# A change to a kernel

A Trainium2 kernel in raw Bass. Each change is traced through the code before it is run; then its result is given, and at the end why.

## The inputs

From the reference program:

~~~python
kernel_name = 'mk_gnn_resnorm_d2_gnn_r64_12c019'
_drawn_inputs = setup_inputs
def setup_inputs(seed: int=0):
    np.random.seed(seed)
    _w = jnp.asarray
    def _rec_inputs():
        import jax
        import jax.numpy as jnp
        _gk = jax.random.key(seed)
        x = 7.22e-05 + 1 * jax.random.normal(jax.random.fold_in(_gk, 1), (100000, 64), jnp.float32)
        src = jax.random.randint(jax.random.fold_in(_gk, 2), (50000,), 0, 100000, jnp.int32)
        dst = jnp.minimum((100000 * jax.random.uniform(jax.random.fold_in(_gk, 3), (50000,)) ** 2.0).astype(jnp.int32), 99999)
        _o = jnp.argsort(dst, stable=True)
        src = src[_o]
        dst = dst[_o]
        return (x, src, dst)
    x, src, dst = _rec_inputs()
    def _L0_gnn_setup():
        import jax, jax.numpy as jnp
        import numpy as np
        N = 2048
        IN_DIM = 64
        OUT_DIM = 64
        K = 6
        E = N * K
        key = jax.random.key(seed)
        k1, k2, k3, k4 = jax.random.split(key, 4)
        x = jax.random.normal(k1, (N, IN_DIM), dtype=jnp.float32)
        W = jax.random.normal(k2, (2 * IN_DIM, OUT_DIM), dtype=jnp.float32) / np.sqrt(2 * IN_DIM)
        b = jax.random.normal(k3, (OUT_DIM,), dtype=jnp.float32) * 0.01
        tgt = jnp.repeat(jnp.arange(N, dtype=jnp.int32), K)
        src = jax.random.randint(k4, (E,), 0, N, dtype=jnp.int32)
        edge_index = jnp.stack([tgt, src], axis=0)
        return {'x': x, 'W': W, 'b': b, 'edge_index': edge_index}
    _L0_gnn_all = _L0_gnn_setup()
    _L0_gnn_in = {k: v for k, v in _L0_gnn_all.items() if k in ('W', 'b')}
    del _L0_gnn_all
    def _L1_gnn_setup():
        import jax, jax.numpy as jnp
        import numpy as np
        N_NODES = 100000
        N_EDGES = 25000
        N_CHANNELS = 64
        HIDDEN_DIM = 32
        POLY_DEGREE = 5
        DEG_CLAMP = 1000000.0
        key = jax.random.key(seed)
        k1, k2, k3, k4, k5, k6 = jax.random.split(key, 6)
        x = jax.random.normal(k1, (N_NODES, N_CHANNELS), dtype=jnp.float32)
        edge_index = jax.random.randint(k2, (2, N_EDGES), 0, N_NODES, dtype=jnp.int32)
        fan1 = N_CHANNELS + 4
        W1 = jax.random.uniform(k3, (HIDDEN_DIM, fan1), jnp.float32, -1.0, 1.0) / np.sqrt(fan1)
        b1 = jax.random.uniform(k4, (HIDDEN_DIM,), jnp.float32, -1.0, 1.0) / np.sqrt(fan1)
        W2 = jax.random.uniform(k5, (POLY_DEGREE + 1, HIDDEN_DIM), jnp.float32, -1.0, 1.0) / np.sqrt(HIDDEN_DIM)
        b2 = jax.random.uniform(k6, (POLY_DEGREE + 1,), jnp.float32, -1.0, 1.0) / np.sqrt(HIDDEN_DIM)
        return {'x': x, 'edge_index': edge_index, 'W1': W1, 'b1': b1, 'W2': W2, 'b2': b2}
    _L1_gnn_all = _L1_gnn_setup()
    _L1_gnn_in = {k: v for k, v in _L1_gnn_all.items() if k in ('W1', 'b1', 'W2', 'b2')}
    del _L1_gnn_all
    return {'x': x, 'src': src, 'dst': dst, 'L0_gnn_W': _L0_gnn_in['W'], 'L0_gnn_b': _L0_gnn_in['b'], 'L1_gnn_W1': _L1_gnn_in['W1'], 'L1_gnn_b1': _L1_gnn_in['b1'], 'L1_gnn_W2': _L1_gnn_in['W2'], 'L1_gnn_b2': _L1_gnn_in['b2']}
def setup_inputs(seed=0):
    import zlib
    import numpy as np
    out = dict(_drawn_inputs(seed))
    spreads = {}
    factors = {'L0_gnn_b': 8.0}
    for name, (base, spread) in spreads.items():
        noise = np.random.default_rng([zlib.crc32(name.encode()), seed]).standard_normal(out[name].shape)
        drawn = base * np.exp(spread * noise) if base else spread * noise
        out[name] = jnp.asarray(drawn.astype(out[name].dtype))
    for name, factor in factors.items():
        out[name] = (out[name] * factor).astype(out[name].dtype)
    return out
~~~

## The kernel

This version passes the check below. Parts that the changes do not touch are left out, as marked.

~~~python
from contextlib import ExitStack, contextmanager
import concourse.bass as bass
from concourse import mybir
FP32, FP16, BF16 = mybir.dt.float32, mybir.dt.float16, mybir.dt.bfloat16
I32, U32, U8 = mybir.dt.int32, mybir.dt.uint32, mybir.dt.uint8
ALU = mybir.AluOpType
ACT = mybir.ActivationFunctionType
AX = mybir.AxisListType
ds = bass.ds
P = 128
N = 100000
C = 64
# ... lines 13 to 25 left out
NROW = 2 * NP
# ... lines 27 to 30 left out
GT = 4
GPOS = GT * P
NG = 100
NT = NG * GT
NPOS = NG * GPOS
assert E + 2 * GPOS <= NPOS
# ... lines 37 to 43 left out
KN = 8
KD = 10
NCH = NC // KD
NST = 2 * GT + KN
# ... lines 48 to 59 left out
    def sem(name):
        held.append(nc.alloc_semaphore(name))
        return held[-1]
# ... lines 63 to 69 left out
        self.eng, self.sem, self.n = eng, sem, 0
# ... lines 71 to 74 left out
def settle(eng, k, *values):
    for v in values:
        eng.lower_val(v)
    eng.wait_ge(k.begun, 1)
    return values
# ... lines 80 to 82 left out
def build(nc, x, src, dst, W0, b0, W1, b1, W2, b2, out):
# ... lines 84 to 96 left out
    with ExitStack() as keep:
        def sb(name, shape, dt=FP32):
            return keep.enter_context(nc.sbuf_tensor(name, shape, dt))
        k = Names()
        k.ident, k.upper, k.ones = sb("ident", [P, P]), sb("upper", [P, P]), sb("ones", [P, P])
        k.iota = sb("iota", [P, NR], FP16)
        k.D, k.spare = sb("D", [NP, NC]), [sb("last", [P, NC]), sb("idle", [P, NC])]
        k.last, k.idle = (t[0:NP, :] for t in k.spare)
        k.coef, k.eps, k.rounds = sb("coef", [P, 8]), sb("eps", [P, 1]), sb("rounds", [1, 8], I32)
        k.Wd, k.Wb = sb("Wd", [P, C]), sb("Wb", [EXT, 2 * C])
        k.begun, k.late_away = nc.alloc_semaphore("begun"), nc.alloc_semaphore("late_away")
        count_and_place(nc, d, k)
        with nc.sbuf_tensor("cont", [C, NPOS + 16], U8) as cont, ExitStack() as scope:
            def sb(name, shape, dt=FP32):
                return scope.enter_context(nc.sbuf_tensor(name, shape, dt))
# ... lines 112 to 115 left out
            with ExitStack() as mixed:
# ... lines 117 to 119 left out
                with ExitStack() as summed:
                    k.sums_ps = summed.enter_context(nc.psum_tensor("sums", [KN, BANK], FP32))
                    k.M2, k.total = (summed.enter_context(nc.sbuf_tensor(nm, [P, NG + 1, NST], FP32)) for nm in ("M2", "total"))
# ... lines 123 to 133 left out
def count_and_place(nc, d, k):
    with ExitStack() as scope:
        def sb(name, shape, dt=FP32):
            return scope.enter_context(nc.sbuf_tensor(name, shape, dt))
        sem = scope.enter_context(semaphores(nc))
# ... lines 139 to 142 left out
        mask = sb("mask", [P, GPOS])
# ... lines 144 to 150 left out
        both = sb("both", [NP, NC])
        start = sb("start", [NP, 2, NC])
        front = scope.enter_context(ExitStack())
        def sb(name, shape, dt=FP32):
            return front.enter_context(nc.sbuf_tensor(name, shape, dt))
# ... lines 156 to 168 left out
        with (nc.sbuf_tensor("ids", [P, 2, BLK, P], I32) as ids,
# ... lines 170 to 173 left out
            def _(pool):
# ... lines 175 to 182 left out
                link(pool.memset(k.ident[:], 0.0))
                link(pool.affine_select(out=k.ident[:], in_=k.ident[:], compare_op=ALU.not_equal, fill=1.0,
# ... lines 185 to 189 left out
                link(pool.affine_select(out=mask[:], in_=mask[:], compare_op=ALU.is_gt, fill=0.0,
                                        base=GPOS - P, pattern=[[-1, GPOS]], channel_multiplier=1))
# ... lines 192 to 195 left out
                link(pool.tensor_copy(k.Wd[0:C, :], k.ident[0:C, 0:C]))
                pool.wait_ge(weights_in, 5 * 16)
                link(pool.tensor_tensor(k.Wd[C:, :], wa[C:, :], wb[C:, :], ALU.subtract))
# ... lines 199 to 229 left out
            def _(pe):
                pe.wait_ge(const_ready, 1)
                pe.wait_ge(rows_ready, 1)
                for which in range(2):
                    for b in range(BLK):
                        last = pe.transpose(tr_ps[:, which, b * P:(b + 1) * P], rows[:, which, b, :], k.ident[:])
# ... lines 236 to 263 left out
        with ExitStack() as inner:
            isb = lambda name, shape, dt=FP32: inner.enter_context(nc.sbuf_tensor(name, shape, dt))
# ... lines 266 to 268 left out
            far = isb("far", [P, 2, 4, NROW])
# ... lines 270 to 320 left out
            def _(act):
                def dst_rows(i, u):
                    act.wait_ge(dst_ready[u], i)
                    for j in range(4):
                        last = act.activation(far[:, u, j], k.iota[:, 0:NROW], ACT.Abs, scale=-1.0,
# ... lines 326 to 329 left out
                    act.activation(ohd[:, u], far[:, u], ACT.Relu, bias=1.0, scale=-1.0).then_inc(dst_ready[u], 1)
# ... lines 331 to 339 left out
            def _(sp):
                parts = d.rec.rearrange("(p a r) f -> p a (r f)", p=P, r=REC_W)
                sp.wait_ge(init, 3)
                with sp.Fori(0, REC // P // REC_W) as c:
                    done, = settle(sp, k, c)
# ... lines 345 to 372 left out
        with ExitStack() as inner:
            isb = lambda name, shape, dt=FP32: inner.enter_context(nc.sbuf_tensor(name, shape, dt))
            hibc = isb("hibc_f", [P, 2, GPOS])
            hiT = isb("hiT_f", [NP + 1, 2, 2, GPOS], BF16)
# ... lines 377 to 393 left out
            def _(dve):
# ... lines 395 to 433 left out
                dve.tensor_scalar(down[:, 1:NP + 1], k.ident[0:NP, 0:NP], -1.0, None, ALU.mult)
# ... lines 435 to 471 left out
            def _(act):
# ... lines 473 to 478 left out
                def steps(i, s):
                    act.wait_ge(added_f[s], i)
                    for j in (2, 3):
                        last = act.activation(ohc[:, s, j], half_iota[:], ACT.Sign, scale=-1.0,
# ... lines 483 to 494 left out
            def _(sp):
                def load(i, s):
                    before, = settle(sp, k, i)
                    sp.wait_ge(hiT_ready[s], before)
                    sp.dma_start(hibc[:, s], d.dst_hi_rows[ds(i * (2 * GPOS) + s * GPOS, GPOS)].partition_broadcast(P)
# ... lines 500 to 507 left out
            def _(pe):
# ... lines 509 to 529 left out
                pe.matmul(down_ps[:], k.ident[0:NP, 0:NP + 1], start[:, 1, 0:QB], start=True, stop=False)
# ... lines 531 to 543 left out
        with ExitStack() as inner:
            isb = lambda name, shape, dt=FP32: inner.enter_context(nc.sbuf_tensor(name, shape, dt))
# ... lines 546 to 609 left out
        with ExitStack() as inner:
            isb = lambda name, shape, dt=FP32: inner.enter_context(nc.sbuf_tensor(name, shape, dt))
            hibc, srcbc = isb("hibc", [P, 2, GPOS]), isb("srcbc", [P, 2, GPOS])
            dist = isb("dist", [NP, 2, GPOS])
            hiT = isb("hiT", [NP, 2, 2, GPOS], BF16)
# ... lines 615 to 620 left out
            eq = isb("eq", [P, 4, GPOS], BF16)
# ... lines 622 to 631 left out
            def _(sp):
                by_column = (d.x.rearrange("(p c) f -> p c f", c=NC), d.x_ext[0:N, :].rearrange("(p c) f -> p c f", c=NC))
                def widen(i, s):
                    before, = settle(sp, k, i * 32)
                    sp.wait_ge(wide_stored[s], before)
                    cols = ds(i * (2 * KN) + s * KN, KN)
                    node_dma(sp, wide_in[s], lambda a, b: wide[a:b, s, :, 0:C], lambda a, b: by_column[0][a:b, cols, :])
                def widened(i, s):
                    again, = settle(sp, k, i + 1)
# ... lines 641 to 643 left out
                def rows(i, s):
                    before, twice = settle(sp, k, i, i * 2)
                    sp.wait_ge(rows_used[s], before)
                    sp.wait_ge(dist_done[s], twice)
                    for to, of in ((hibc, d.hi_rows), (srcbc, d.src_rows)):
                        sp.dma_start(to[:, s], of[ds(i * GPOS + s * (ET // 2 * P), GPOS)].partition_broadcast(P)
# ... lines 650 to 685 left out
            def _(dve):
                def ranks(i, s):
                    dve.wait_ge(rows_in[s], i * 32 + 32)
                    for j in range(4):
                        t, n = ds(i * 4 + s * (ET // 2) + j, 1), (j + 1) * P
                        last = dve.scalar_tensor_tensor(eq[:, j, 0:n], srcbc[:, s, 0:n], recs[:, t, 1],
                                                        mask[:, GPOS - n:GPOS], ALU.is_equal, ALU.mult,
# ... lines 693 to 718 left out
                def turn(i, s, first=False):
# ... lines 720 to 732 left out
                turn(0, 0, first=True)
                turn(0, 1)
                with dve.Fori(1, LAST) as i:
                    for s in range(2):
                        turn(i, s)
                turn(LAST, 0)
# ... lines 739 to 742 left out
            def _(pe):
# ... lines 744 to 748 left out
                for s in range(2):
                    for h in range(2):
                        last = pe.matmul(tps[s][:, h, 0:NR], k.ident[0:NP, 0:NP], start[:, s, h * NR:(h + 1) * NR],
# ... lines 752 to 781 left out
            def _(act):
                def rows(i, s):
# ... lines 784 to 790 left out
                    act.activation(hiT[:, s], dist[:], ACT.Relu, bias=1.0, scale=-1.0).then_inc(hiT_ready[s], 1)
# ... lines 792 to 797 left out
                def factor(i, s):
                    act.wait_ge(wide_in[s], i * 32 + 32)
                    act.wait_ge(nd_ready, 1)
                    act.activation(wide[:, s, :, D_COL:], nd_all[:, ds(i * (2 * KN) + s * KN, KN), :], ACT.Copy
                                   ).then_inc(wide_ready[s], 1)
                def high(s, batches):
                    act.wait_ge(added[s], batches)
                    act.activation(table[:, s, 0], tps[s][:, :, 0:NR], ACT.Copy).then_inc(high_ready[s], 1)
                def low(s, batches):
                    act.wait_ge(low_left[s], batches + 1)
                    act.activation(table[:, s, 1], tps[s][:, :, 0:NR], ACT.Copy).then_inc(table_ready[s], 1)
                for sign in range(2):
                    act.activation(eye[:, sign], k.ident[0:NP, 0:NP], ACT.Copy, scale=1.0 - 2.0 * sign)
                act.activation(lift[:], k.ident[:], ACT.Copy, scale=LIFT).then_inc(lift_ready, 1)
                act.activation(lower[:], k.ones[:, 0:1], ACT.Copy, scale=-LIFT).then_inc(lowered, 1)
# ... lines 813 to 893 left out
def pipeline(eng, groups, ns, *steps):
    most = max(lag for lag, _, _ in steps)
    head = -(-most // ns)
    assert all(last >= groups - 1 - lag for lag, last, _ in steps)
    def period(t, i=None):
        for lag, last, step in steps:
            g = t - lag
            if i is not None:
                step(i + g // ns, g % ns)
            elif 0 <= g <= last:
                step(g // ns, g % ns)
    for t in range(head * ns):
        period(t)
    with eng.Fori(head, groups // ns) as i:
        for s in range(ns):
            period(s, i)
    for t in range(groups, groups + most):
        period(t)
def edge_pass(nc, d, k):
    NS = 4
    LAST = NG - 3
    assert (NG - 2) * GPOS >= E and NG * KN == NC
    with ExitStack() as scope:
        def sb(nm, shape, dt=FP32):
            return scope.enter_context(nc.sbuf_tensor(f"{nm}_M", shape, dt))
        def ps(nm, shape, n=2):
            return [scope.enter_context(nc.psum_tensor(f"{nm}{s}_M", shape, FP32)) for s in range(n)]
        sem = scope.enter_context(semaphores(nc))
        def slots(*names):
            return [[sem(f"{nm}{s}_M") for s in range(NS)] for nm in names]
        ids = sb("ids", [P, NS, GT, 2])
        behind = sb("behind", [P, NS, GT, 1])
        at = sb("at", [P, NS, GT], U32)
        rows = sb("rows", [P, NS, GT, EXTW])
        pair = sb("pair", [P, NS, GT, 2 * C])
        chunk = sb("chunk", [NP, NS, KN, C])
        st = sb("st", [P, NS, 2 * GT + KN, 6])
        delta, both, std, rstd, shift = (sb(nm, [P, NS, NST]) for nm in ("delta", "both", "std", "rstd", "shift"))
        far_a, far_b = sb("far_a", [P, NS, GT]), sb("far_b", [P, NS, GT])
        ends = sb("ends", [P, NS, GT])
        idle_r = sb("idle_r", [NP, NS, KN])
        xT = sb("xT", [EXT, 2, GPOS])
# ... lines 936 to 943 stand in the diff
        ru, tu = sb("c_ru", [P, ROUNDS * 4 * HT]), sb("c_tu", [P, ROUNDS * 4 * HT])
# ... lines 945 to 950 stand in the diff
        far_ab, far_ready, pT_done, pairT_ready = slots("far_ab", "far_ready", "pT_done", "pairT_ready")
        back_done, u_done, small, M2_done, std_done, shift_done = slots(
            "back_done", "u_done", "small", "M2_done", "std_done", "shift_done")
        idle_ready, chunk_summed, far_back, row_ready, row_summed, row_away = slots(
            "idle_ready", "chunk_summed", "far_back", "row_ready", "row_summed", "row_away")
        zeroed, begun, told, d_blank = sem("zeroed_M"), sem("begun_M"), sem("told_M"), sem("d_blank_M")
        dev_done, mch = sem("dev_done_M"), sem("mch_M")
        d_all, d_ready, d_in, d_kept = (sem(f"{nm}_M") for nm in ("d_all", "d_ready", "d_in", "d_kept"))
        block = scope.enter_context(nc.Block())
        FAR_ST, CH_ST = slice(0, GT), slice(2 * GT, NST)
        SMALL = 5
        M2c, total_c = k.M2[0:NP, 0:NG, 2 * GT:], k.total[0:NP, 0:NG, 2 * GT:]
        M2u = k.M2[:, 3:3 + LAST + 1, GT:2 * GT]
        def chunks(kept):
            return kept[:].rearrange("p (g n) -> p g n", n=KN)
        def all_squares(eng):
            for s in range(NS):
                eng.wait_ge(M2_done[s], NG // NS + (1 if s == 0 else 0))
        def two_before(eng, i, s, sems):
            if s >= 2:
                eng.wait_ge(sems[s - 2], i + 1)
            else:
                eng.wait_ge(sems[s - 2 + NS], i)
        def tiles(i, s):
            return ds(i * (NS * GT) + s * GT, GT)
        def columns(i, s):
            return ds(i * (NS * KN) + s * KN, KN)
        def group(kept, i, s):
            return kept[:].rearrange("p g n -> p (g n)")[:, ds(i * (NS * NST) + s * NST, NST)]
        def positions(i, s, more=0):
            return ds(i * (NS * GPOS) + s * GPOS + more, GPOS)
        def records(table, i, s):
            return table[positions(i, s), :].rearrange("(j p) f -> p j f", p=P)
        def three_on(i, s):
            return (i, s + 3) if s + 3 < NS else (i + 1, s + 3 - NS)
        def behind_all(i, s):
            return isinstance(i, int) and i * NS + s == NG
        @block.sync
        def _(sp):
            by_column = d.x.rearrange("(p c) f -> p c f", c=NC)
            def load_ids(i, s):
                if not isinstance(i, int) or i:
                    before, = settle(sp, k, i * NS + (s - NS + 1))
                    sp.wait_ge(told, before)
                else:
                    settle(sp, k)
                with nc.allow_non_contiguous_dma(reason="two ids of each record"):
                    sp.dma_start(ids[:, s], d.rec[positions(i, s, 1), C:EXT].rearrange("(j p) f -> p j f", p=P)
                                 ).then_inc(ids_in[s], 16)
                    sp.dma_start(behind[:, s], d.rec[positions(i, s, 2), C + 1:EXT].rearrange("(j p) f -> p j f", p=P)
# ... lines 1001 to 1007 stand in the diff
                before, = settle(sp, k, i)
                sp.wait_ge(chunk_summed[s], before)
                node_dma(sp, chunk_in[s], lambda a, b: chunk[a:b, s], lambda a, b: by_column[a:b, columns(i, s), :])
            def give(i, s):
                again, = settle(sp, k, i + 1)
                sp.wait_ge(far_back[s], again)
                sp.wait_ge(row_ready[s], again)
                sp.dma_start(records(d.tab[1], i, s), given[:, s]).then_inc(row_away[s], 16)
                sp.dma_start(records(d.tab[0], i, s), given[:, s, :, 0:2 * C]).then_inc(row_away[s], 16)
                sp.dma_start(records(d.own, i, s), given[:, s, :, C:3 * C]).then_inc(row_away[s], 16)
            pipeline(sp, NG, NS, (0, NG - 1, load_ids), (1, NG - 1, load_chunk), (2, LAST, load_x), (8, LAST, give))
            for s in range(NS):
                sp.wait_ge(row_away[s], (LAST // NS + (1 if s <= LAST % NS else 0)) * 48)
        @block.gpsimd
        def _(pool):
            def gather(g):
                i, s = divmod(g, NS)
                pool.wait_ge(ids_ready[s], i + 1)
                if i:
                    pool.wait_ge(zT_done[s], i)
                    pool.wait_ge(far_ready[s], i)
                for j in range(GT):
                    pool.indirect_dma_start(
                        out=rows[:, s, j, :], out_offset=None, in_=d.x_ext,
                        in_offset=bass.IndirectOffsetOnAxis(ap=at[:, s, j:j + 1], axis=0),
                    ).then_inc(gathered[s], 16)
            def factor(t):
                pool.wait_ge(told, t // GT + 1)
# ... lines 1036 to 1044 left out
            for g in range(NG):
                gather(g)
                upto = max(0, (g - 8) * D_GT * 4 // 9)
                for t in range(asked, upto):
                    factor(t)
                asked = max(asked, upto)
            for t in range(asked, EARLY_D):
                factor(t)
            pool.wait_ge(d_all, EARLY_D * 16)
            pool.wait_ge(told, NG)
            with pool.Fori(0, pool.value_load(k.rounds[0:1, 7:8], min_val=1, max_val=(NT - EARLY_D) // D_GT)) as i:
                issued, landed, at_tile = settle(pool, k, i + 1, i * (16 * D_GT) + 16 * D_GT, i * D_GT + EARLY_D)
                pool.tensor_copy(d_at[:], k.to[:, ds(at_tile, D_GT)]).then_inc(d_ready, 1)
                pool.wait_ge(k.begun, 1)
                pool.wait_ge(d_ready, issued)
                for j in range(D_GT):
                    pool.indirect_dma_start(
                        out=d_got[:, j:j + 1], out_offset=None, in_=d.factor,
                        in_offset=bass.IndirectOffsetOnAxis(ap=d_at[:, j:j + 1], axis=0),
                        bounds_check=N - 1, oob_is_err=False,
                    ).then_inc(d_in, 16)
                pool.wait_ge(d_in, landed)
                pool.tensor_copy(k.Ds[:, ds(at_tile, D_GT)], d_got[:]).then_inc(d_kept, 1)
                pool.wait_ge(d_kept, issued)
        @block.tensor
        def _(pe):
            def product(i, s):
                pe.wait_ge(xT_ready[s], i + 1)
# ... lines 1073 to 1091 stand in the diff
                pe.wait_ge(gathered[s], rows_in)
                pe.wait_ge(marked[s], i + 1)
                if s:
                    pe.wait_ge(xT_ready[s - 1], i + 1)
                else:
                    pe.wait_ge(xT_ready[NS - 1], i)
                for j in range(GT):
                    last = pe.transpose(zT[:, j * P:(j + 1) * P], rows[:, s, j, 0:C + 1], k.ident[:])
                last.then_inc(zT_done[s], 1)
            def combine(i, s):
# ... lines 1102 to 1109 stand in the diff
            def sum_chunk(i, s):
                settle(pe, k)
                pe.wait_ge(idle_ready[s], i + 1)
                pe.matmul(k.sums_ps[:], idle_r[:, s], chunk[:, s].rearrange("p a c -> p (a c)"),
                          start=False, stop=True, skip_group_check=True).then_inc(chunk_summed[s], 1)
            def sum_rows(i, s):
                settle(pe, k)
                pe.wait_ge(row_ready[s], i + 1)
                pe.matmul(k.sums_ps[0:GT, 0:GT * C], ends[:, s], row[:, s],
                          start=False, stop=True, skip_group_check=True).then_inc(row_summed[s], 1)
# ... lines 1120 to 1127 stand in the diff
                act.wait_ge(zT_done[s], i + 1)
                two_before(act, i, s, vT_done)
                act.activation(xT[0:C + 1, s % 2], zT[:], ACT.Copy).then_inc(xT_ready[s], 1)
            def follow(i, s):
                act.wait_ge(vT_done[s], i + 1)
                act.activation(k.cont[:, positions(i, s, 1)], vT[s % 2][C:2 * C, :], ACT.Copy).then_inc(cont_ready[s], 1)
            def penalty(i, s):
                act.wait_ge(cont_ready[s], i + 1)
                two_before(act, i, s, max_done)
                act.activation(pen[:, s % 2], k.cont[:, positions(i, s)], ACT.Identity, scale=-NEG, bias=lowest[0:C, :]
                               ).then_inc(pen_ready[s], 1)
            def far(i, s):
                act.wait_ge(marked[s], i + 1)
                act.wait_ge(row_summed[s], i)
                act.activation(ends[:, s], rows[:, s, :, C], ACT.Identity, scale=-1.0, bias=k.ones[:, 0:1])
                act.wait_ge(far_ab[s], i + 1)
                act.wait_ge(pT_done[s], i)
                for j in range(GT):
                    last = act.activation(pair[:, s, j, 0:C], rows[:, s, j, 0:C], ACT.Identity,
                                          scale=far_a[:, s, j:j + 1], bias=far_b[:, s, j:j + 1])
# ... lines 1148 to 1159 stand in the diff
                act.activation(std[:, s], group(k.M2, i, s), ACT.Sqrt, bias=k.eps[:], scale=1.0 / C).then_inc(std_done[s], 1)
            def make_rows(i, s):
                n, b = three_on(i, s)
                act.wait_ge(shift_done[b], n + 1)
# ... lines 1164 to 1170 stand in the diff
            pipeline(act, NG, NS, (4, LAST, follow), (4, LAST, penalty), (4, LAST, far), (3, LAST, turned),
                     (7, LAST, make_rows), (4, LAST, pair_turned), (6, LAST, give_sums), (3, NG, deviation))
            all_squares(act)
            act.activation(chunks(k.dev), M2c, ACT.Sqrt, bias=k.eps[0:NP, :], scale=1.0 / C).then_inc(dev_done, 1)
        @block.vector
        def _(dve):
            dve.memset(k.cont[:, 0:1], 0)
            dve.memset(k.cont[:, (LAST + 1) * GPOS:], 0)
            dve.memset(lowest[:], NEG)
            dve.memset(best[:, NS - 1, GPOS - 1:GPOS], 0.0)
            dve.memset(sums[:, NS - 1, GPOS - 1:GPOS], 0.0)
# ... lines 1182 to 1187 stand in the diff
                dve.wait_ge(ids_in[s], i * 32 + 32)
                dve.wait_ge(gathered[s], i * (GT * 16))
                dve.tensor_copy(at[:, s], ids[:, s, :, 0]).then_inc(ids_ready[s], 1)
            def mark(i, s):
                dve.wait_ge(gathered[s], i * (GT * 16) + GT * 16)
                dve.tensor_tensor(rows[:, s, :, C], ids[:, s, :, 1], behind[:, s, :, 0], ALU.is_equal).then_inc(marked[s], 1)
            def far_factors(i, s):
                dve.wait_ge(shift_done[s], i + 1)
                dve.wait_ge(far_ready[s], i)
                weight = rows[:, s, :, D_COL + 2]
                dve.tensor_tensor(far_a[:, s], rstd[:, s, FAR_ST], weight, ALU.mult)
                dve.tensor_tensor(far_b[:, s], shift[:, s, FAR_ST], weight, ALU.mult).then_inc(far_ab[s], 1)
            def far_moments(i, s):
                dve.tensor_copy(k.nd[:, tiles(i, s), :], rows[:, s, :, D_COL:])
                for j in range(GT):
                    dve.bn_stats(st[:, s, j], rows[:, s, j, 0:C])
                dve.wait_ge(marked[s], i + 1)
# ... lines 1205 to 1213 stand in the diff
                    dve.wait_ge(chunk_in[s], i * 32 + 32)
                for j in range(KN):
                    last = dve.bn_stats(st[0:NP, s, 2 * GT + j], chunk[:, s, j])
# ... lines 1217 to 1225 stand in the diff
                dve.tensor_tensor(both[:, s], st[:, s, :, 2], st[:, s, :, 5], ALU.add).then_inc(small[s], 1)
                dve.wait_ge(shift_done[s], i)
                dve.tensor_tensor(group(k.total, i, s), st[:, s, :, 1], st[:, s, :, 4], ALU.add)
                dve.wait_ge(small[s], i * SMALL + 2)
                dve.scalar_tensor_tensor(delta[:, s], delta[:, s], C / 4.0, delta[:, s], ALU.mult, ALU.mult
                                         ).then_inc(small[s], 1)
                dve.wait_ge(small[s], i * SMALL + 4)
                dve.wait_ge(std_done[s], i)
                dve.tensor_tensor(group(k.M2, i, s), both[:, s], delta[:, s], ALU.add).then_inc(M2_done[s], 1)
            def running_max(i, s):
# ... lines 1236 to 1242 stand in the diff
            def inverse(i, s):
                dve.wait_ge(std_done[s], i + 1)
                dve.reciprocal(rstd[:, s], std[:, s]).then_inc(small[s], 1)
            def running_sum(i, s):
                prev = (s - 1) % NS
                dve.wait_ge(pT_done[s], i + 1)
                dve.wait_ge(cont_ready[s], i + 1)
                dve.wait_ge(back_done[s], i)
                dve.wait_ge(sum_done[prev], i + 1 if s else i)
                dve.tensor_tensor_scan(sums[:, s], k.cont[:, positions(i, s)], pT[s % 2][0:C, :],
                                       sums[:, prev, GPOS - 1:GPOS], ALU.mult, ALU.add).then_inc(sum_done[s], 1)
            def shifts(i, s):
                dve.wait_ge(small[s], i * SMALL + 5)
                dve.scalar_tensor_tensor(shift[:, s], group(k.total, i, s), -0.5, rstd[:, s], ALU.mult, ALU.mult
                                         ).then_inc(shift_done[s], 1)
                if behind_all(i, s):
                    return
# ... lines 1260 to 1268 stand in the diff
            link(dve.memset(k.qs[:], 0.0))
            by_group = lambda kept: kept[:].rearrange("p (g n) -> p g n", n=GT)
            link(dve.tensor_scalar(by_group(tu), M2u, 1.0 / C, EPS, ALU.mult, ALU.add))
            link(dve.reciprocal(ru[:], tu[:]))
            link(dve.tensor_tensor(by_group(ru), by_group(ru), M2u, ALU.mult))
            link(dve.scalar_tensor_tensor(tu[:], k.to[:, 0:ROUNDS * 4 * HT], FAR, ru[:], ALU.is_lt, ALU.mult,
                                          accum_out=k.qrow[:]))
            dve.wait_ge(dev_done, 1)
            link(dve.reciprocal(k.rn[:], k.dev[:]))
            link(dve.scalar_tensor_tensor(chunks(k.mean2), total_c, -0.5, chunks(k.rn), ALU.mult, ALU.mult))
            link(dve.scalar_tensor_tensor(k.t[:], k.mean2[:], 1.0, k.idle[:], ALU.mult, ALU.mult, accum_out=k.qs[0:NP, 1:2]))
            link(dve.tensor_tensor(chunks(k.M2n), M2c, chunks(k.rn), ALU.mult))
            link(dve.tensor_tensor(k.M2n[:], k.M2n[:], k.rn[:], ALU.mult))
            link(dve.scalar_tensor_tensor(k.t[:], k.M2n[:], 1.0, k.idle[:], ALU.mult, ALU.mult, accum_out=k.qs[0:NP, 0:1]))
            link(dve.tensor_tensor(k.qs[:, 0:1], k.qs[:, 0:1], k.qrow[:], ALU.add))
def mixing(nc, d, k):
    F = C + 4
    with ExitStack() as own:
        def sb(nm, shape):
            return own.enter_context(nc.sbuf_tensor(nm, shape, FP32))
        blocks, part, csum, feat = sb("c_blocks", [KN, BANK]), sb("c_part", [1, BANK]), sb("c_sum", [1, C]), sb("c_feat", [1, F])
        tiny = sb("c_tiny", [1, 10])
        w1, b1, prod, h = sb("c_w1", [HID, F]), sb("c_b1", [HID, 1]), sb("c_prod", [HID, F]), sb("c_h", [HID, 2])
        w2, b2, lg, cf = sb("c_w2", [HID, NCOEF]), sb("c_b2", [1, NCOEF]), sb("c_lg", [1, 8]), sb("c_cf", [1, 8])
        sem = own.enter_context(semaphores(nc))
# ... lines 1294 to 1300 left out
        def _(sp):
# ... lines 1302 to 1304 left out
            with nc.allow_non_contiguous_dma(reason="192 weights, turned"):
                sp.dma_start(w2[:], d.W2.rearrange("k h -> h k")).then_inc(w_in, 16)
        @block.vector
        def _(dve):
            link = Chain(dve, vch)
            dve.tensor_tensor(blocks[:].rearrange("p (a c) -> p a c", c=C), k.sums_ps[:].rearrange("p (a c) -> p a c", c=C),
                              bc(k.ident[0:KN, 0:KN], C), ALU.mult).then_inc(to_pe, 1)
# ... lines 1312 to 1363 left out
HT = 2
HPOS = HT * P
# ... lines 1366 to 1379 left out
def sum_pass(nc, d, k, name, coef, gather, chunks, store=None, late=None):
    NS = 4
    first, final = coef == 5, coef == 1
    width = gather.shape[1]
    with ExitStack() as scope:
        def sb(nm, shape, dt=FP32):
            return scope.enter_context(nc.sbuf_tensor(f"{nm}_{name}", shape, dt))
        def ps(nm, shape):
            return [scope.enter_context(nc.psum_tensor(f"{nm}{s}_{name}", shape, FP32)) for s in range(NS)]
        sem = scope.enter_context(semaphores(nc))
# ... lines 1390 to 1396 left out
        sums = sb("sums", [C, NS, HPOS])
        if final:
            Dk = sb("Dk", [P, ROUNDS * NS * HT])
        else:
            back = sb("back", [P, NS, HT, C])
        node = sb("node", [NP, NS, KD, C])
        if late:
# ... lines 1404 to 1408 left out
            l_D, l_total, l_delta, l_both, l_M2, l_std, l_rstd, l_shift = (
                sb(f"l_{nm}", [P, NS * HT]) for nm in ("D", "total", "delta", "both", "M2", "std", "rstd", "shift"))
# ... lines 1411 to 1432 left out
        def places_ready(eng, place):
            if not final:
                return None
            return lambda *turns: settle(eng, k, *(at for i in turns for at in (place(i), place(i, ROUNDS))))
# ... lines 1437 to 1440 left out
        def _(pool):
            n = rounds(pool)
            with pool.Fori(0, n) as i:
                for s in range(NS):
                    again, before = settle(pool, k, i + 1, i)
                    pool.wait_ge(at_ready[s], again)
                    pool.wait_ge(z_ready[s], before)
# ... lines 1448 to 1453 left out
        def _(act):
# ... lines 1455 to 1461 left out
            def result(i, s):
                act.wait_ge(node_in[s], i * 32 + 32)
                for j in range(KD):
                    col = ds(i * (NS * KD) + ((s + c0) * KD + j), 1)
                    last = act.activation(node[:, s, j], node[:, s, j], ACT.Identity, scale=k.M2n[:, col], bias=k.mean2[:, col])
# ... lines 1467 to 1469 left out
            if late:
                act.activation(l_to[:], k.to[:, here], ACT.Copy)
                act.wait_ge(l_M2_done, 1)
                act.activation(l_std[:], l_M2[:], ACT.Sqrt, bias=k.coef[:, 7:8], scale=1.0 / C).then_inc(l_std_done, 1)
                act.wait_ge(l_shift_done, 1)
                for j in range(NS * HT):
                    last = act.activation(l_row[:, j], l_y[:, j], ACT.Identity, scale=l_rstd[:, j:j + 1],
# ... lines 1477 to 1479 left out
            if first:
                act.activation(k.dev[:], k.M2n[:], ACT.Sqrt, bias=k.coef[0:NP, 7:8], scale=1.0 / C).then_inc(dev_done, 1)
# ... lines 1482 to 1486 left out
        def _(dve):
# ... lines 1488 to 1490 left out
            dve.memset(sums[:, NS - 1, HPOS - 1:HPOS], 0.0).then_inc(blank, 1)
# ... lines 1492 to 1529 left out
            def running_sum(i, s):
# ... lines 1531 to 1534 left out
                dve.tensor_tensor_scan(sums[:, s], k.cont[:, ds(place(i) * (NS * HPOS) + s * HPOS, HPOS)], zT[s][:, 0:HPOS],
                                       sums[:, prev, HPOS - 1:HPOS], ALU.mult, ALU.add).then_inc(scanned[s], 1)
            def give_back(i, s):
                dve.wait_ge(backT_done[s], i + 1)
                dve.wait_ge(away[s], i * leaves)
                of, to = backT[s][:, 0:HT * C], back[:, s].rearrange("p j c -> p (j c)")
# ... lines 1541 to 1553 left out
            def late_moments():
# ... lines 1555 to 1560 left out
                for j in range(NS * HT):
                    last = dve.bn_stats(l_st[:, j], l_y[:, j])
# ... lines 1563 to 1575 left out
            if final:
                staggered(dve, more, NS, (0, fetch_next), (2, mix), (4, keep_ahead), (2, weigh_both), (3, running_sum),
                          (2, add_near), ready=places_ready(dve, place), **extra)
            elif first:
                staggered(dve, more, NS, (0, fetch_next), (2, weigh), (4, give_back), (3, running_sum), early=dense_factors)
            else:
                staggered(dve, more, NS, (0, fetch_next), (2, mix), (4, give_back), (2, weigh), (3, running_sum), **extra)
        @block.tensor
        def _(pe):
            def turn(i, s):
                again, before = settle(pe, k, i + 1, i)
                pe.wait_ge(z_ready[s], again)
                pe.wait_ge(scanned[s], before)
                for j in range(HT):
                    last = pe.transpose(zT[s][:, j * P:(j + 1) * P], z[:, s, j, :], k.ident[:])
                last.then_inc(zT_done[s], 1)
            def turn_back(i, s):
                again, before = settle(pe, k, i + 1, i)
                pe.wait_ge(scanned[s], again)
                pe.wait_ge(back_ready[s], before)
                for j in range(HT):
                    last = pe.transpose(backT[s][:, j * C:(j + 1) * C], sums[:, s, j * P:(j + 1) * P],
                                        k.ident[0:C, 0:C])
                last.then_inc(backT_done[s], 1)
            staggered(pe, rounds_more(pe), NS, (0, turn), (1, turn_back))
        @block.sync
        def _(sp):
            def load(i, s):
                before, = settle(sp, k, i)
                sp.wait_ge(back_ready[s], before)
                sp.dma_start(own[:, s], position_rows(own_sums, place(i), s)).then_inc(own_in[s], 16)
            def give(i, s):
                again, = settle(sp, k, i + 1)
                sp.wait_ge(back_ready[s], again)
                for table in stores:
                    sp.dma_start(position_rows(table, i, s), back[:, s]).then_inc(away[s], 16)
# ... lines 1612 to 1622 left out
            if stores:
                landed, = settle(sp, k, n * leaves)
                for s in range(NS):
                    sp.wait_ge(away[s], landed)
def results(nc, d, k):
    NS = 4
    with ExitStack() as scope:
        def sb(nm, shape, dt=FP32):
            return scope.enter_context(nc.sbuf_tensor(f"{nm}_L", shape, dt))
        sem = scope.enter_context(semaphores(nc))
# ... lines 1633 to 1636 left out
        own, row = both_own[:, :, :, 0:C], both_own[:, :, :, C:2 * C]
        y, res = sb("y", [P, NS, HT, C]), sb("res", [P, NS, HT, C])
        st = sb("st", [P, NS, HT, 6])
        total, delta, both, M2, std, rstd, shift = (
            sb(nm, [P, NS, HT]) for nm in ("total", "delta", "both", "M2", "std", "rstd", "shift"))
# ... lines 1642 to 1655 left out
        def _(sp):
            def load(i, at, s):
                before, = settle(sp, k, i)
                sp.wait_ge(y_done[s], before)
# ... lines 1660 to 1670 left out
        def _(pool):
# ... lines 1672 to 1677 left out
            with pool.Fori(0, end) as i:
                pool.wait_ge(k.late_away, NS * HT * LATE * 16)
                for s in range(NS):
                    again, = settle(pool, k, i + 1)
# ... lines 1682 to 1688 left out
            landed, = settle(pool, k, end * (HT * 16))
# ... lines 1690 to 1692 left out
        def _(act):
            def target(i, at, s):
                act.wait_ge(away[s], i * (HT * 16))
                act.activation(to[:, s], k.to[:, position_tiles(at, s)], ACT.Copy).then_inc(to_ready[s], 1)
            def deviation(i, s):
                act.wait_ge(M2_done[s], i + 1)
                act.wait_ge(shift_done[s], i)
                act.activation(std[:, s], M2[:, s], ACT.Sqrt, bias=k.coef[:, 7:8], scale=1.0 / C).then_inc(std_done[s], 1)
            def result(i, s):
                act.wait_ge(shift_done[s], i + 1)
                act.wait_ge(away[s], i * (HT * 16))
                for j in range(HT):
                    last = act.activation(res[:, s, j], y[:, s, j], ACT.Identity, scale=rstd[:, s, j:j + 1],
                                          bias=shift[:, s, j:j + 1])
                last.then_inc(res_ready[s], 1)
            def round_of(i, at):
                settle(act, k, i, at)
                for s in range(NS):
                    deviation(i, s)
                for s in range(NS):
                    target(i, at, s)
# ... lines 1714 to 1720 left out
        def _(dve):
# ... lines 1722 to 1726 left out
            def whole(i, at, s, part, factor):
                dve.wait_ge(own_in[s], i * 16 + 16)
                dve.wait_ge(res_ready[s], i)
                for j in range(HT):
                    last = dve.scalar_tensor_tensor(y[:, s, j], part(j), factor[:, ds(at * (NS * HT) + (s * HT + j), 1)],
                                                    row[:, s, j], ALU.mult, ALU.add)
# ... lines 1733 to 1737 left out
            def moments(i, s):
                dve.wait_ge(y_done[s], i + 1)
                for j in range(HT):
                    last = dve.bn_stats(st[:, s, j], y[:, s, j])
                last.then_inc(small[s], 1)
            def spread(i, s):
                dve.wait_ge(small[s], i * SMALL + 1)
                dve.tensor_tensor(delta[:, s], st[:, s, :, 1], st[:, s, :, 4], ALU.subtract).then_inc(small[s], 1)
                dve.tensor_tensor(both[:, s], st[:, s, :, 2], st[:, s, :, 5], ALU.add).then_inc(small[s], 1)
                dve.tensor_tensor(total[:, s], st[:, s, :, 1], st[:, s, :, 4], ALU.add)
# ... lines 1748 to 1753 left out
            def shifts(i, s):
                dve.wait_ge(std_done[s], i + 1)
                dve.reciprocal(rstd[:, s], std[:, s]).then_inc(small[s], 1)
                dve.wait_ge(small[s], i * SMALL + 5)
                dve.scalar_tensor_tensor(shift[:, s], total[:, s], -0.5, rstd[:, s], ALU.mult, ALU.mult
                                         ).then_inc(shift_done[s], 1)
            def round_of(i, at, make_rows):
                settle(dve, k, i, at)
                for s in range(NS):
                    make_rows(i, at, s)
                    moments(i, s)
                for s in range(NS):
                    spread(i, s)
                for s in range(NS):
                    shifts(i, s)
# ... lines 1769 to 1788 left out
~~~

## The check

Each version is built for the chip and then run in the instruction-level simulator with its race detector on. The run must end, and the outputs must be finite and agree with the reference within bounds. A version can fail by a data race, a semaphore race, a deadlock, NaN or inf, wrong values, a read of memory that it has not written, or a refusal by the build. The simulator fills memory that was never written with NaN and refuses most reads of bytes that still belong to an earlier tile.

## Change 1, to the kernel above

~~~diff
--- before.py
+++ after.py
@@ -936,8 +936,9 @@
         pen = sb("pen", [C, 2, GPOS])
         lowest = sb("lowest", [P, 1])
         best = sb("best", [P, NS, GPOS])
-        sums = sb("sums", [C, NS, GPOS])
-        u = sb("u", [P, NS, GT, C])
+        both_T = sb("both_T", [P, NS, GPOS])
+        sums, uT = both_T[0:C], both_T[C:]
+        WdP = sb("WdP", [P, P])
         given = sb("given", [P, NS, GT, 3 * C])
         row, far_sum = given[:, :, :, 2 * C:3 * C], given[:, :, :, C:2 * C]
         zero = sb("zero", [P, BANK], BF16)
@@ -945,6 +946,7 @@
         d_at, d_got = sb("d_at", [P, D_GT], U32), sb("d_got", [P, D_GT])
         zT, vT, pT = ps("zT", [C + 1, BANK], 1)[0], ps("vT", [2 * C, BANK]), ps("pT", [P, BANK])
         back = ps("back", [P, GT, P])
+        h_done = [sem(f"h_done{s}_M") for s in range(NS)]
         ids_in, x_in, chunk_in, ids_ready, gathered = slots("ids_in", "x_in", "chunk_in", "ids_ready", "gathered")
         marked, zT_done, xT_ready, vT_done, cont_ready = slots("marked", "zT_done", "xT_ready", "vT_done", "cont_ready")
         pen_ready, max_done, sum_done = slots("pen_ready", "max_done", "sum_done")
@@ -1001,7 +1003,7 @@
                                  ).then_inc(ids_in[s], 16)
             def load_x(i, s):
                 before, = settle(sp, k, i)
-                sp.wait_ge(u_done[s], before)
+                sp.wait_ge(pT_done[s], before)
                 sp.dma_start(pair[:, s, :, C:2 * C], d.rec[positions(i, s, 1), 0:C].rearrange("(j p) f -> p j f", p=P)
                              ).then_inc(x_in[s], 16)
             def load_chunk(i, s):
@@ -1073,19 +1075,19 @@
                 two_before(pe, i, s, max_done)
                 two_before(pe, i, s, cont_ready)
                 pe.matmul(vT[s % 2][:], k.Wb[:], xT[:, s % 2], start=True, stop=True).then_inc(vT_done[s], 1)
-            def best_back(i, s):
+            def layer(i, s):
                 settle(pe, k)
                 pe.wait_ge(max_done[s], i + 1)
                 pe.wait_ge(pairT_ready[s], i + 1)
-                two_before(pe, i, s, u_done)
+                pe.wait_ge(sum_done[s], i + 1)
+                pe.matmul(pT[s % 2][:], WdP[:], best[:, s], start=True, stop=True).then_inc(h_done[s], 1)
+            def both_back(i, s):
+                settle(pe, k)
+                pe.wait_ge(u_done[s], i + 1)
+                two_before(pe, i, s, row_ready)
                 two_before(pe, i, s, far_back)
                 for j in range(GT):
-                    pe.matmul(back[s % 2][:, j, 0:C], best[:, s, j * P:(j + 1) * P], k.Wd[:], start=True, stop=True)
-            def sums_back(i, s):
-                settle(pe, k)
-                pe.wait_ge(sum_done[s], i + 1)
-                for j in range(GT):
-                    last = pe.transpose(back[s % 2][:, j, C:2 * C], sums[:, s, j * P:(j + 1) * P], k.ident[0:C, 0:C])
+                    last = pe.transpose(back[s % 2][:, j, :], both_T[:, s, j * P:(j + 1) * P], k.ident[:])
                 last.then_inc(back_done[s], 1)
             def turn(i, s):
                 rows_in, = settle(pe, k, i * (GT * 16) + GT * 16)
@@ -1102,8 +1104,7 @@
                 src_rows, = settle(pe, k, i * 16 + 16)
                 pe.wait_ge(x_in[s], src_rows)
                 pe.wait_ge(far_ready[s], i + 1)
-                two_before(pe, i, s, pairT_ready)
-                two_before(pe, i, s, sum_done)
+                two_before(pe, i, s, u_done)
                 for j in range(GT):
                     last = pe.transpose(pT[s % 2][:, j * P:(j + 1) * P], pair[:, s, j, :], k.ident[:])
                 last.then_inc(pT_done[s], 1)
@@ -1120,8 +1121,8 @@
             pe.wait_ge(begun, 1)
             pe.wait_ge(zeroed, 1)
             pe.matmul(k.sums_ps[:], zero[:, 0:KN], zero[:], start=True, stop=True)
-            pipeline(pe, NG, NS, (4, LAST, product), (8, LAST, sum_rows), (3, LAST, turn), (5, LAST, best_back),
-                     (4, LAST, combine), (5, LAST, sums_back), (4, NG - 1, sum_chunk))
+            pipeline(pe, NG, NS, (5, LAST, layer), (4, LAST, product), (6, LAST, both_back), (8, LAST, sum_rows), (3, LAST, turn),
+                     (4, LAST, combine), (4, NG - 1, sum_chunk))
         @block.scalar
         def _(act):
             def turned(i, s):
@@ -1148,12 +1149,12 @@
                 last.then_inc(far_ready[s], 1)
             def pair_turned(i, s):
                 act.wait_ge(pT_done[s], i + 1)
-                act.wait_ge(back_done[s], i)
+                act.wait_ge(u_done[s], i)
                 act.activation(best[C:, s], pT[s % 2][C:, :], ACT.Copy).then_inc(pairT_ready[s], 1)
             def give_sums(i, s):
-                act.wait_ge(u_done[s], i + 1)
+                act.wait_ge(back_done[s], i + 1)
                 act.wait_ge(row_away[s], i * 48)
-                act.activation(far_sum[:, s], back[s % 2][:, :, C:2 * C], ACT.Copy).then_inc(far_back[s], 1)
+                act.activation(far_sum[:, s], back[s % 2][:, :, 0:C], ACT.Copy).then_inc(far_back[s], 1)
             def deviation(i, s):
                 act.wait_ge(M2_done[s], i + 1)
                 act.wait_ge(shift_done[s], i)
@@ -1164,7 +1165,7 @@
                 act.wait_ge(row_summed[s], i)
                 act.wait_ge(row_away[s], i * 48)
                 for j in range(GT):
-                    last = act.activation(row[:, s, j], u[:, s, j], ACT.Identity, scale=rstd[:, b, GT + j:GT + j + 1],
+                    last = act.activation(row[:, s, j], back[s % 2][:, j, C:2 * C], ACT.Identity, scale=rstd[:, b, GT + j:GT + j + 1],
                                           bias=shift[:, b, GT + j:GT + j + 1])
                 last.then_inc(row_ready[s], 1)
             act.wait_ge(begun, 1)
@@ -1182,6 +1183,8 @@
             dve.memset(st[:], 0.0)
             dve.memset(given[:, :, :, 0:C], 0.0)
             dve.memset(xT[C:EXT, :, :], 1.0).then_inc(begun, 1)
+            dve.memset(WdP[:, 0:C], 0.0)
+            dve.tensor_copy(WdP[:, C:], k.Wd[:])
             dve.memset(zero[:], 0.0).then_inc(zeroed, 1)
             dve.wait_ge(begun, 1)
             def target(i, s):
@@ -1205,9 +1208,9 @@
                 dve.scalar_tensor_tensor(k.to[:, tiles(i, s)], rows[:, s, :, C], FAR, ids[:, s, :, 1], ALU.mult, ALU.add
                                          ).then_inc(told, 1)
             def first_layer(i, s):
-                dve.wait_ge(back_done[s], i + 1)
-                dve.wait_ge(row_ready[s], i)
-                dve.scalar_tensor_tensor(u[:, s], back[s % 2][:, :, 0:C], 0.0, pair[:, s, :, C:2 * C], ALU.max, ALU.add
+                dve.wait_ge(h_done[s], i + 1)
+                dve.wait_ge(back_done[s], i)
+                dve.scalar_tensor_tensor(uT[:, s], pT[s % 2][C:, :], 0.0, best[C:, s], ALU.max, ALU.add
                                          ).then_inc(u_done[s], 1)
             def chunk_moments(i, s):
                 if not behind_all(i, s):
@@ -1217,9 +1220,9 @@
                 last.then_inc(small[s], 1)
             def row_moments(i, s):
                 n, b = three_on(i, s)
-                dve.wait_ge(u_done[s], i + 1)
+                dve.wait_ge(back_done[s], i + 1)
                 for j in range(GT):
-                    dve.bn_stats(st[:, b, GT + j], u[:, s, j])
+                    dve.bn_stats(st[:, b, GT + j], back[s % 2][:, j, C:2 * C])
             def moments(i, s):
                 dve.wait_ge(small[s], i * SMALL + 1)
                 dve.tensor_tensor(delta[:, s], st[:, s, :, 1], st[:, s, :, 4], ALU.subtract).then_inc(small[s], 1)
@@ -1236,7 +1239,7 @@
                 prev = (s - 1) % NS
                 dve.wait_ge(pen_ready[s], i + 1)
                 dve.wait_ge(vT_done[s], i + 1)
-                dve.wait_ge(back_done[s], i)
+                dve.wait_ge(u_done[s], i)
                 dve.wait_ge(max_done[prev], i + 1 if s else i)
                 dve.tensor_tensor_scan(best[0:C, s], pen[:, s % 2], vT[s % 2][0:C, :], best[0:C, prev, GPOS - 1:GPOS],
                                        ALU.add, ALU.max).then_inc(max_done[s], 1)
@@ -1260,9 +1263,9 @@
                 dve.wait_ge(chunk_summed[s], i)
                 dve.tensor_tensor(idle_r[:, s], rstd[0:NP, s, CH_ST], k.idle[:, columns(i, s)], ALU.mult
                                   ).then_inc(idle_ready[s], 1)
-            pipeline(dve, NG, NS, (1, NG - 1, target), (3, NG - 1, mark), (4, NG, inverse), (6, LAST, first_layer), (4, NG, shifts),
-                     (4, LAST, far_factors), (3, NG - 1, far_moments), (6, LAST, row_moments), (3, NG, chunk_moments),
-                     (3, NG, moments), (4, LAST, running_max), (4, LAST, running_sum))
+            pipeline(dve, NG, NS, (1, NG - 1, target), (3, NG - 1, mark), (4, NG, inverse), (4, NG, shifts),
+                     (4, LAST, far_factors), (3, NG - 1, far_moments), (5, LAST, first_layer), (6, LAST, row_moments),
+                     (3, NG, chunk_moments), (3, NG, moments), (4, LAST, running_max), (4, LAST, running_sum))
             link = Chain(dve, mch)
             all_squares(dve)
             dve.wait_ge(told, NG)
~~~

### Trace

1. The diff, hunk by hunk.
- Buffers: `sums` and `u` give way to `both_T [P, NS, GPOS]`, with `sums` on partitions 0-63 and `uT` on 64-127. `WdP [P, P]` is new.
- Semaphores: `h_done`, four of them.
- SP: `load_x` waits `pT_done` instead of `u_done`.
- PE: `best_back` and `sums_back` become `layer` (into `pT[s % 2]`) and `both_back` (into `back[s % 2]`). `combine` waits `u_done` two groups back. The step list is reordered.
- ACT: `pair_turned` waits `u_done`. `give_sums` waits `back_done` and reads columns 0:C of `back`. `make_rows` reads columns C:2C of `back`.
- DVE: `WdP` is filled. `first_layer` reads `pT[C:]` and `best[C:]`. `row_moments` reads `back`. `running_max` waits `u_done`. Steps are reordered, with `first_layer` at lag 5.

2. Space and semaphores. `sums` took 4*512*4 = 8 KiB per partition, as `both_T` does. `u` (4 KiB) goes and `WdP` (0.5 KiB) comes, so SBUF shrinks. The PSUM tensors are the same. `slots` yields 29*4 = 116 semaphores in this pass, and `h_done` adds four more.

3. Is `WdP` written before its first read? `dve.memset(WdP[:, 0:C], 0.0)` and `dve.tensor_copy(WdP[:, C:], k.Wd[:])` precede `dve.memset(zero[:], 0.0).then_inc(zeroed, 1)`. PE does `pe.wait_ge(zeroed, 1)` before its pipeline, and VectorE is a strict FIFO. `k.Wd` comes from the earlier pool block. This closes.

4. Values. `matmul(pT, WdP, best)` gives zeros on rows 0-63 and Wd.T @ best on rows 64-127. `first_layer` forms max(that, 0) + `best[C:, s]`, and `best[C:, s]` is the transposed `pair[:, s, :, C:2 * C]`, so it equals the old `u` transposed. Each transpose of a `both_T` block puts sums in columns 0:C and u in C:2C. `give_sums` and `make_rows` take the matching halves.

5. Operand legality. `first_layer` has one PSUM input, one SBUF input and an SBUF output, all starting at partition 64. `bn_stats` has one PSUM input and ACT one fp32 PSUM input. The matmul has 512 fp32 columns, one bank. All are legal.

6. `pT[s % 2]`. Take g = 5 (i = 1, s = 1). `combine` writes bank 1, `running_sum` reads rows 0-63 and `pair_turned` reads rows 64-127. Those two read different quadrants of the bank, which the Trainium skill's PSUM page says is clean. `layer` then waits `max_done[1] >= 2`, `pairT_ready[1] >= 2` and `sum_done[1] >= 2`, so both readers are finished. `first_layer` waits `h_done[1] >= 2`. `combine` of g = 7 (s = 3) waits `u_done[1] >= 2`. The removed waits on `pairT_ready` and `sum_done` follow from that chain.

7. Reuse of slots.
- `best[0:C, s]` and `best[C:, s]` are rewritten after `u_done[s] >= i`, which follows `h_done` and so follows both the matmul read and the `first_layer` read.
- `uT` and `sums` are rewritten after `back_done[s] >= i`.
- The x half of `pair` is now read only by `combine`, so `pT_done` covers `load_x`.
- `back[s % 2]` is rewritten after `row_ready` and `far_back` of two groups before. `row_ready` also implies `row_moments`, because `make_rows` waits `shift_done` of g + 3, and that lies behind `moments` of g + 3, which follows `row_moments` of g on DVE.

8. Does a cycle of waits arise? In a middle period t, PE begins with `layer(t-5)`, whose producers ran at lag 4 in period t-1. `both_back(t-6)` needs `u_done(t-6)`, from DVE at t-1, and `row_ready(t-8)`, from ACT at t-1. `combine(t-4)` needs `u_done(t-6)` and `far_ready(t-4)`. The latter comes from DVE `far_factors(t-4)`, which stands ahead of DVE `first_layer(t-5)`. DVE `row_moments(t-6)` needs `back_done(t-6)`, which PE gives before `turn`. ACT `make_rows(t-7)` needs `shift_done(t-4)`, given early in DVE's period t. No cycle is seen.
- First trips: at t = 5 `layer(0)` runs and its count is 1. `both_back(0)` has two_before counts of 0.
- Last trips: `first_layer(97)` falls at t = 102. `row_moments(97)` falls at t = 103 and writes the slot of group 100, which `moments(100)` reads later in that period. `shifts(100)` at t = 104 releases `make_rows(97)`.

9. Does `small` still count five? The increments are `chunk_moments`, delta, both, delta squared and `inverse`. `row_moments` adds none, so `SMALL = 5` holds.

10. Can two engines meet in one `back` bank? `ps("back", [P, GT, P])` is 4*128*4 = 2048 bytes, exactly one bank on all 128 partitions. After `both_back` of g = 4 (i = 1, s = 0) raises `back_done[0]` to 2:
- ACT: `act.wait_ge(back_done[s], i + 1)`, then `act.activation(far_sum[:, s], back[s % 2][:, :, 0:C], ACT.Copy)`.
- DVE: `dve.wait_ge(back_done[s], i + 1)`, then `dve.bn_stats(st[:, b, GT + j], back[s % 2][:, j, C:2 * C])`.

Both sit at lag 6, so both are in period 10. The other `give_sums` wait is `row_away`, at (g - 4)'s store. Does ACT's own queue order them? Ahead of `give_sums(4)` stand `make_rows(3)`, which waits `shift_done` of group 6, and `pair_turned(6)`, which waits `pT_done` of group 6. DVE's `row_moments(4)` stands behind `shifts(6)` in DVE's step list, so `shift_done` of group 6 does not depend on it. `pT_done(6)` comes from `combine(6)`, which waits `u_done(4)`, also ahead of `row_moments(4)`. Nothing puts the DVE read first. In the other direction, `row_moments(4)` needs nothing from `give_sums(4)`. The two reads are unordered.

11. Does that matter for reads in disjoint columns? The Trainium skill's PSUM page says ScalarE and VectorE reading one bank and quadrant at once raises `PSUM_COLLISION` even at disjoint columns, and returns wrong data to readers. Before the change `give_sums` waited `act.wait_ge(u_done[s], i + 1)`, which put it behind the DVE read of the same bank. That order is gone. `make_rows` is safe, since `shift_done` places it after `row_moments`.

12. Byte by byte there is no write in that pair, so a detector that counts only overlapping bytes with a write would stay silent. The check counts a PSUM bank conflict among data races, but how it treats two reads is not shown. The engines run this pair for nearly every group, so an overlap is available from group 0 on.

13. Weighing. Arithmetic, slots, space and wait cycles close. The one fault is the unordered ACT and DVE reads of a `back` bank between `give_sums` and `row_moments`. The forecast is a bank conflict reported as a race, with real doubt because both accesses are reads.

Verdict before the run: it fails with a data race (chance of passing: 46 in 100).

### Result

The version failed with a data race.

~~~text
PsumBankConflict: PSUM bank conflict (core 0): Activation READ(back0_M) and the earlier DVE READ(back0_M) both use PSUM bank 6, partitions 0-31, and nothing orders them: the earlier instruction is DVE instruction #4153 and engine Activation is only synchronized with DVE instructions through #4142.
Prior Instruction I-8288 : DVE BNStats out=[dt.float32@st_M_set+330:[[384, 128], [1, 6]]] in=[dt.float32@back0_M_set+448:[[512, 128], [1, 64]]] 
Current Instruction I-7772 : ACT Activation wait:S[row_away0_M]>=0 out=[dt.float32@given_M_set+64:[[3072, 128], [192, 4], [1, 64]]] in=[dt.float32@back0_M_set:[[512, 128], [128, 4], [1, 64]], 0, 1, 0] func=ActivationFunctionType.Copy  update:S[far_back0_M]++1
~~~

## Trying a fix

Steps 10 and 11 found this fault. The ACT read is `give_sums` of slot 0; the DVE read at `back0_M` +448 is `row_moments` for j = 3, writing `st` +330 in slot 3. ACT is synchronized only through #4142, short of #4153. `give_sums` must follow `row_moments`.

~~~diff
--- before.py
+++ after.py
@@ -1171,5 +1171,5 @@
             act.wait_ge(begun, 1)
             pipeline(act, NG, NS, (4, LAST, follow), (4, LAST, penalty), (4, LAST, far), (3, LAST, turned),
-                     (7, LAST, make_rows), (4, LAST, pair_turned), (6, LAST, give_sums), (3, NG, deviation))
+                     (7, LAST, make_rows), (4, LAST, pair_turned), (7, LAST, give_sums), (3, NG, deviation))
             all_squares(act)
             act.activation(chunks(k.dev), M2c, ACT.Sqrt, bias=k.eps[0:NP, :], scale=1.0 / C).then_inc(dev_done, 1)
~~~

At lag 7 `give_sums` of a group runs on ACT after `make_rows` of that group, whose wait on `shift_done` of g + 3 already lies behind `row_moments` of g. No semaphore or space is added. `both_back` of g + 2 runs in period g + 8 and needs `far_back` of g from period g + 7, so no cycle appears. `give` at lag 8 still follows. A second, hidden fault is the main doubt. Chance of passing: 87 in 100.

The patched version passed the check.

The run confirms that lag 7 puts `give_sums` behind the DVE read and that the waits still end; the patched version was not run on a chip. The patch cures the fault, with no wait or semaphore added. It gives up the overlap of the two reads of `back`, and holds the copy of the sums behind `shift_done` of g + 3. `both_back` waited for that already, through `row_ready`. The order now rests on the lag of `give_sums` in ACT's step list.

## Why change 1 failed

The deciding rule is on the Trainium skill's PSUM page: ScalarE and VectorE may not use one PSUM bank and quadrant unordered, even when both read.

In the starting kernel `act.wait_ge(u_done[s], i + 1)` put the ACT read after the DVE read of `back`.

A run on a chip can go wrong: that page measures ScalarE-read with VectorE-read, disjoint columns included, raising `PSUM_COLLISION` with wrong data. This kernel was not run on a chip.

The trace in hindsight. The forecast was right, and steps 10 and 11 decided it. The DVE read of `back` that the lost wait had covered was that of `first_layer`. The trip worked by hand was group 4; the message reports group 0, the same pair one turn earlier.

Step 8 has one false phrase: `far_ready(t-4)` "comes from DVE `far_factors(t-4)`". ACT's `far` raises `far_ready`, after waiting `far_ab`, which `far_factors` raises; the absence of a cycle there still holds, and the patched version ran to its end.

Recounted and sound: 29*4 = 116 semaphores, 8 KiB, 4 KiB, a 2048-byte bank, five `small` increments, and last trips 102, 103 and 104.

The result settles step 12's doubt: the detector does count two unordered reads of one bank.

To carry over. When a change makes a second engine use a PSUM tile, or drops a wait that had ordered two engines' accesses, check that any two accesses by different engines to the same bank and quadrant are ordered, even when both are reads and even at disjoint columns.
